# A change to a kernel

A Trainium2 kernel in raw Bass for eight cores. Each change is traced through the code before it is run; then its result is given, and at the end why.

## The inputs

From the reference program:

~~~python
kernel_name = 'mk_seq_postln_d1_jaxref_1024_255f34'
def setup_inputs(seed: int = 0):
    np.random.seed(seed)
    _w = jnp.asarray
    def _L0_attn_setup():
        import jax, jax.numpy as jnp
        import numpy as np
        D_MODEL = 1024
        N_HEADS = 16
        D_HEAD = D_MODEL // N_HEADS
        BLOCK = 128
        B, T = (2, 2048)
        def _flash_attention(Q, K, V, block_size, scale):
            Bb, H, Tt, d = Q.shape
            n_blocks = Tt // block_size
            Kb = K.reshape(Bb, H, n_blocks, block_size, d).transpose(2, 0, 1, 3, 4)
            Vb = V.reshape(Bb, H, n_blocks, block_size, d).transpose(2, 0, 1, 3, 4)
            starts = jnp.arange(n_blocks) * block_size
            q_pos = jnp.arange(Tt)
            def step(carry, xs):
                m, l, acc = carry
                kb, vb, st = xs
                scores = scale * jnp.einsum('bhtd,bhsd->bhts', Q, kb)
                kv_pos = st + jnp.arange(block_size)
                future = kv_pos[None, :] > q_pos[:, None]
                scores = jnp.where(future[None, None], -jnp.inf, scores)
                m_new = jnp.maximum(m, jnp.max(scores, axis=-1, keepdims=True))
                p = jnp.exp(scores - m_new)
                corr = jnp.exp(m - m_new)
                l = corr * l + jnp.sum(p, axis=-1, keepdims=True)
                acc = corr * acc + jnp.einsum('bhts,bhsd->bhtd', p, vb)
                return ((m_new, l, acc), None)
            m0 = jnp.full((Bb, H, Tt, 1), -jnp.inf, dtype=jnp.float32)
            l0 = jnp.zeros((Bb, H, Tt, 1), dtype=jnp.float32)
            a0 = jnp.zeros((Bb, H, Tt, d), dtype=jnp.float32)
            (m, l, acc), _ = jax.lax.scan(step, (m0, l0, a0), (Kb, Vb, starts))
            return acc / jnp.maximum(l, 1e-12)
        key = jax.random.key(seed)
        ks = jax.random.split(key, 5)
        x = jax.random.normal(ks[0], (B, T, D_MODEL), dtype=jnp.float32)
        def init_w(k):
            return jax.random.normal(k, (D_MODEL, D_MODEL), dtype=jnp.float32) / np.sqrt(D_MODEL).astype(np.float32)
        return {'x': x, 'Wq': init_w(ks[1]), 'Wk': init_w(ks[2]), 'Wv': init_w(ks[3]), 'Wo': init_w(ks[4])}
    _L0_attn_in = _L0_attn_setup()
    def _L0_ffn_setup():
        import jax, jax.numpy as jnp
        import numpy as np
        DIM = 1024
        HIDDEN = 3072
        SCALE = 1.0 / 127.0
        def _dequant(w_int, dtype):
            return w_int.astype(dtype) * jnp.asarray(SCALE, dtype)
        key = jax.random.key(seed)
        k_x, k_g, k_u, k_d = jax.random.split(key, 4)
        x = jax.random.normal(k_x, (4, 2048, DIM), dtype=jnp.float32)
        w_gate = jax.random.randint(k_g, (HIDDEN, DIM), -127, 128, dtype=jnp.int32)
        w_up = jax.random.randint(k_u, (HIDDEN, DIM), -127, 128, dtype=jnp.int32)
        w_down = jax.random.randint(k_d, (DIM, HIDDEN), -127, 128, dtype=jnp.int32)
        return {'x': x, 'w_gate': w_gate, 'w_up': w_up, 'w_down': w_down}
    _L0_ffn_in = _L0_ffn_setup()
    _d = {
        "L0_attn_x": _L0_attn_in["x"],
        "L0_attn_Wq": _L0_attn_in["Wq"],
        "L0_attn_Wk": _L0_attn_in["Wk"],
        "L0_attn_Wv": _L0_attn_in["Wv"],
        "L0_attn_Wo": _L0_attn_in["Wo"],
        "L0_ffn_w_gate": _L0_ffn_in["w_gate"],
        "L0_ffn_w_up": _L0_ffn_in["w_up"],
        "L0_ffn_w_down": _L0_ffn_in["w_down"],
    }
    _x0 = _d["L0_attn_x"]
    _d["L0_attn_x"] = jax.random.normal(jax.random.fold_in(jax.random.key(seed), 1), (4, 4096, 1024), dtype=_x0.dtype)
    del _x0
    return _d
~~~

## The kernel

This version passes the check below. Parts that the changes do not touch are left out, as marked.

~~~python
import numpy as np
import ml_dtypes
from contextlib import ExitStack
import concourse.bass as bass
import concourse.mybir as mybir
from concourse.bass_utils import run_bass_kernel_spmd
F32 = mybir.dt.float32
BF16 = mybir.dt.bfloat16
I32 = mybir.dt.int32
AF = mybir.ActivationFunctionType
AX = mybir.AxisListType
ALU = mybir.AluOpType
SBUF_BASE = 16512
FULL_CFG = dict(D=1024, NH=16, DH=64, HID=3072, T=4096, B=4,
                SCALE=0.125, QSCALE=1.0 / 127.0, EPS=1e-5)
# ... lines 16 to 33 left out
    def inc(self, instr, k=1):
        instr.then_inc(self.h, k)
        self.n += k
        return self.n
def wait(engine, sem, value):
    if value > 0:
        engine.wait_ge(sem.h, value)
def bank_steps(g):
    steps = []
    for kb in range(8 * g):
# ... lines 44 to 49 left out
    steps.append(([(own + 2, 256, 256, 0), (oth + 2, 256, 256, 256)], (2, 256)))
    return steps
def build_program(cfg):
    D, NH, HID, T = cfg["D"], cfg["NH"], cfg["HID"], cfg["T"]
    NCH = D // 128
    NHC = HID // 128
    TOWN = T // 2
    NTS = T // 512
    NBANK = TOWN // 512
    NPASS = NH // 2
    NTT = TOWN // 128
# ... lines 61 to 63 left out
    QS = cfg["QSCALE"]
    VW = 4 * 65
    EPS = float(cfg["EPS"])
    nc = bass.Bass("TRN2", target_bir_lowering=False, num_devices=1)
    pe, dve, act, pool, sp_q = nc.tensor, nc.vector, nc.scalar, nc.gpsimd, nc.sync
    xP = nc.dram_tensor("xP", [NTS, 128, NCH * 512], F32, kind="ExternalInput").ap()
    xtok = nc.dram_tensor("xtok", [TOWN, D], F32, kind="ExternalInput").ap()
    wqP = nc.dram_tensor("wqP", [NPASS, 128, NCH * 128], F32, kind="ExternalInput").ap()
    wkP = nc.dram_tensor("wkP", [NPASS, 128, NCH * 128], F32, kind="ExternalInput").ap()
    wvP = nc.dram_tensor("wvP", [NPASS // 2, 128, NCH * 256], F32, kind="ExternalInput").ap()
    woP = nc.dram_tensor("woP", [128, NCH * D], F32, kind="ExternalInput").ap()
    wguP = nc.dram_tensor("wguP", [NHC, 128, 2 * D], I32, kind="ExternalInput").ap()
    wdP = nc.dram_tensor("wdP", [128, NHC * D], I32, kind="ExternalInput").ap()
# ... lines 77 to 79 left out
    yout = nc.dram_tensor("yout", [TOWN, D], F32, kind="ExternalOutput").ap()
    linvd = nc.dram_tensor("linvd", [NPASS * NBANK, 1024], F32, kind="Internal").ap()
    wgub = nc.dram_tensor("wgub", [NHC, 128, 2 * D], BF16, kind="Internal").ap()
    wdb = nc.dram_tensor("wdb", [128, NHC * D], BF16, kind="Internal").ap()
    KB = 1024
    st = ExitStack()
    with st:
# ... lines 87 to 100 left out
        xb = [at_a(f"xb{i}", [128, NCH * 512], BF16) for i in range(NTS)]
        at_a = region(A0)
        x1 = [at_a(f"x1_{t}", [128, D], F32) for t in range(NTT)]
        at_b = region(B0)
        ofm = at_b("ofm", [128, NCH * TOWN], BF16)
        wkq = [at_b(f"wkq{i}", [128, NCH * 128], BF16) for i in range(4)]
        wkb, wqb = [wkq[2], wkq[0]], [wkq[3], wkq[1]]
        wvb = [at_b(f"wvb{i}", [128, NCH * 256], BF16) for i in range(2)]
        at_b = region(B0 + 32 * KB)
        wob = at_b("wob", [128, NCH * D], BF16)
        at_b = region(B0)
        wd = at_b("wd", [128, NHC * D], BF16)
        at_c = region(C0)
        kbuf = [at_c(f"kbuf{i}", [128, T], BF16) for i in range(2)]
        qbuf = [at_c(f"qbuf{i}", [128, TOWN], BF16) for i in range(2)]
        vbuf = [at_c(f"vbuf{i}", [128, 32 * VW], BF16) for i in range(2)]
        at_c = region(C0)
        ybf = [at_c(f"ybf{i}", [128, D], BF16) for i in range(3)]
# ... lines 119 to 124 left out
        wgu = [at_c(f"wgu{i}", [128, 2 * D], BF16) for i in range(NWB)]
# ... lines 126 to 147 left out
        s_pe = Sem(st, nc, "s_pe")
        s_dve = Sem(st, nc, "s_dve")
        s_act = Sem(st, nc, "s_act")
        s_ini = Sem(st, nc, "s_ini")
        s_xb = [Sem(st, nc, f"s_xb{i}") for i in range(NTS)]
        s_wk = [Sem(st, nc, f"s_wk{i}") for i in range(2)]
        s_wq = [Sem(st, nc, f"s_wq{i}") for i in range(2)]
        s_wv = [Sem(st, nc, f"s_wv{i}") for i in range(2)]
# ... lines 156 to 158 left out
        s_wo = Sem(st, nc, "s_wo")
        s_x1 = [Sem(st, nc, f"s_x1{i}") for i in range(4)]
# ... lines 161 to 170 left out
        for i in range(2):
            ones_at = vbuf[i][:, :].rearrange("p (k c) -> p k c", c=65)[:, :, 64:65]
# ... lines 173 to 175 left out
        wk_at, wq_at, wv_at = {}, {}, {}
        def load_wk(p):
            wk_at[p] = s_wk[p % 2].inc(pool.dma_start(wkb[p % 2][:, :], wkP[p]), 16)
        def load_wq(p):
            wq_at[p] = s_wq[p % 2].inc(pool.dma_start(wqb[p % 2][:, :], wqP[p]), 16)
        def load_wv(v):
            wv_at[v] = s_wv[v % 2].inc(pool.dma_start(wvb[v % 2][:, :], wvP[v]), 16)
        def load_x(ts):
            s_xb[ts].inc(pool.dma_start(xb[ts][:, :], xP[ts]), 16)
# ... lines 185 to 187 left out
        load_wv(0)
        for ts in range(1, NTS):
            load_x(ts)
        load_wk(1)
        load_wq(1)
        load_wv(1)
        att_ps = ExitStack()
        sps = [att_ps.enter_context(nc.psum_tensor(f"sps{i}", [128, 1024], F32))
               for i in range(2)]
        ops = att_ps.enter_context(nc.psum_tensor("ops", [65, 1024], F32))
        pp = [att_ps.enter_context(nc.psum_tensor(f"pp{i}", [128, 512], F32))
              for i in range(2)]
        PIECE, LAST, WAITS = 1, 2, 3
        pp_free = [0, 0]
        pp_turn = [0]
        def next_pp():
            i = pp_turn[0] % 2
# ... lines 205 to 210 stand in the diff
            wait(pe, s_wk[p % 2], wk_at[p])
            wait(pe, s_xb[ts], 16)
            for c in range(NCH):
                mm = pe.matmul(pp[i][:, :], wkb[p % 2][:, c * 128:(c + 1) * 128],
                               xb[ts][:, c * 512:(c + 1) * 512],
                               start=(c == 0), stop=(c == NCH - 1))
                if c < NCH - 1:
                    yield 1.0
            s_pe.inc(mm)
            wait(dve, s_pe, s_pe.n)
            s_dve.inc(dve.tensor_copy(kbuf[p % 2][:, ts * 512:(ts + 1) * 512], pp[i][:, :]))
            pp_free[i] = s_dve.n
            k_ready[p] = s_dve.n
            yield 1.0
        def q_group(p, g):
            i = next_pp()
            wait(pe, s_dve, pp_free[i])
            wait(pe, s_wq[p % 2], wq_at[p])
            wait(pe, s_xb[2 * g], 16)
            for c in range(NCH):
                mm = pe.matmul(pp[i][:, :], wqb[p % 2][:, c * 128:(c + 1) * 128],
                               xb[2 * g][:, c * 512:(c + 1) * 512],
                               start=(c == 0), stop=(c == NCH - 1))
                if c < NCH - 1:
                    yield 1.0
            s_pe.inc(mm)
            wait(dve, s_pe, s_pe.n)
            s_dve.inc(dve.tensor_scalar_mul(qbuf[p % 2][:, g * 512:(g + 1) * 512],
                                            pp[i][:, :], cfg["SCALE"]))
            pp_free[i] = s_dve.n
            q_ready[p] = s_dve.n
            yield 1.0
        def v_group(v, ts, half):
            i = next_pp()
            wait(pe, s_dve, pp_free[i])
            wait(pe, s_wv[v % 2], wv_at[v])
            wait(pe, s_xb[ts], 16)
            for b in range(2):
                t0 = (2 * half + b) * 128
                for c in range(NCH):
                    mm = pe.matmul(pp[i][:, b * 256:(b + 1) * 256],
                                   xb[ts][:, c * 512 + t0:c * 512 + t0 + 128],
                                   wvb[v % 2][:, c * 256:(c + 1) * 256],
                                   start=(c == 0), stop=(c == NCH - 1))
                    if b == 0 or c < NCH - 1:
                        yield 0.52
            s_pe.inc(mm)
            wait(dve, s_pe, s_pe.n)
            kb = ts * 4 + half * 2
            dst = vbuf[v % 2][:, kb * VW:(kb + 2) * VW].rearrange(
                "p (k c) -> p k c", c=65)[:, :, 0:64]
            src = pp[i][:, :].rearrange("p (k c) -> p k c", c=64)
            s_dve.inc(dve.tensor_copy(dst, src))
# ... lines 264 to 337 stand in the diff
        act_c = [0]
        e8_free = [0]
        def squares(p, part):
            src = (kbuf[p % 2][:, 0:2048], kbuf[p % 2][:, 2048:4096], qbuf[p % 2][:, :])[part]
            wait(dve, s_dve, max(k_ready[p], q_ready.get(p, 0)))
            wait(dve, s_pe, sq_free[0])
            for h in range(2):
                s_dve.inc(dve.tensor_mul(sq[:, h * 1024:(h + 1) * 1024],
                                         src[:, h * 1024:(h + 1) * 1024],
                                         src[:, h * 1024:(h + 1) * 1024]))
            sq_at[0] = s_dve.n
        def norms(p, part):
            i = next_pp()
            wait(pe, s_dve, max(pp_free[i], sq_at[0], preset))
            for j in range(4):
                mm = pe.matmul(pp[i][32 * j:32 * j + 32, :], onesb[:, :],
                               sq[:, j * 512:(j + 1) * 512], start=True, stop=True)
            s_pe.inc(mm)
            sq_free[0] = s_pe.n
            wait(dve, s_pe, s_pe.n)
            s_dve.inc(dve.reduce_max(red[:, part:part + 1], pp[i][:, :], axis=AX.X))
            pp_free[i] = s_dve.n
            nrm_at[part] = s_dve.n
# ... lines 361 to 369 left out
        def gather_max(p):
            i = next_pp()
            wait(pe, s_dve, max(pp_free[i], sq_at[1]))
            e8_free[0] = s_pe.inc(pe.matmul(pp[i][:, 0:8], onesf[:, :], e8[:, :],
# ... lines 374 to 376 left out
            s_dve.inc(dve.reduce_max(kq[:, 0:2], pp[i][:, 0:8].rearrange(
                "p (a b) -> p a b", a=2), axis=AX.X))
            pp_free[i] = s_dve.n
            sq_at[1] = s_dve.n
        def roots(p):
# ... lines 382 to 386 left out
            c_ready[p] = s_dve.inc(dve.scalar_tensor_tensor(
                cbias[p % 2][:, 0:1], kq[:, 0:1], -1.0, kq[:, 1:2],
                op0=ALU.mult, op1=ALU.mult))
        pending = []
        tick = [0]
        pieces = [(wgub[n], wguP[n]) for n in range(NHC)]
        pieces += [(wdb[:, n * 2 * D:(n + 1) * 2 * D], wdP[:, n * 2 * D:(n + 1) * 2 * D])
                   for n in range(NHC // 2)]
        def convert_piece():
            if pieces:
                to, of = pieces.pop(0)
                wait(pool, s_pe, s_pe.n)
                s_cv.inc(pool.dma_start(to, of), 16)
        def wo_load(n):
            s_wo.inc(pool.dma_start(wob[:, n * D:(n + 1) * D], woP[:, n * D:(n + 1) * D]), 16)
        def x1_load(t, x_done):
            wait(pool, s_pe, x_done)
            s_x1[t // 4].inc(pool.dma_start(x1[t][:, :], xtok[t * 128:(t + 1) * 128, :]), 16)
        def x_done(tiles):
            for k, t in enumerate(range(2 * tiles[0], 2 * tiles[-1] + 2)):
                pending.append((tick[0] + 1 + 3 * k, lambda t=t, n=s_pe.n: x1_load(t, n)))
# ... lines 408 to 457 stand in the diff
            if ts % 2 == 0:
                for _ in q_group(0, ts // 2):
                    pass
            if ts < NTS - 1:
                for h in range(2):
                    for _ in v_group(0, ts, h):
                        pass
            if ts == NTS // 2:
                squares(0, 0)
            if ts == NTS // 2 + 1:
                norms(0, 0)
# ... lines 469 to 479 stand in the diff
        norms(0, 1)
        squares(0, 2)
        for _ in v_group(0, NTS - 1, 1):
# ... lines 483 to 489 stand in the diff
        for p in range(NPASS):
            for g in range(NBANK):
                bs = bank_steps(g)
                for n, (segs, mask) in enumerate(bs):
                    plan.append(dict(p=p, g=g, unit=p * NBANK + g, segs=segs, mask=mask,
                                     first=(n == 0), last=(n == len(bs) - 1),
                                     opens=(g == 0 and n == 0)))
        exp_at = {}
        pt_at = {}
        pv_at = {}
        evac_at = [0]
        wo_ready = {}
        def scores(j):
            s = plan[j]
            p, g = s["p"], s["g"]
            buf = sps[j % 2]
            kt, qt = kbuf[p % 2], qbuf[p % 2]
            if j >= 2:
                wait(pe, s_act, exp_at[j - 2])
            if s["opens"]:
                wait(pe, s_dve, max(k_ready[p], q_ready[p]))
            for kb, q0, w, so in s["segs"]:
                for h in range(2):
                    r = slice(64 * h, 64 * h + 64)
                    mm = pe.matmul(buf[:, h * 512 + so:h * 512 + so + w],
                                   kt[r, kb * 128:kb * 128 + 128],
                                   qt[r, g * 512 + q0:g * 512 + q0 + w],
                                   start=True, stop=True)
            s_pe.inc(mm)
            wait(act, s_pe, s_pe.n)
            if s["opens"]:
                wait(act, s_dve, c_ready[p])
# ... lines 522 to 524 left out
        def masks(j):
            s = plan[j]
            if s["mask"] is None:
                return
            kind, stride = s["mask"]
            wait(dve, s_act, exp_at[j])
            if j == 0:
                wait(dve, s_ini, s_ini.n)
            t = pt[j % NPT][:, :]
            m = mk[:, kind * 512:(kind + 1) * 512]
            if stride == 1:
                tv = t.rearrange("p (h q) -> p h q", h=2)[:, :, 0:128]
                mv_ = m[:, 0:256].rearrange("p (h q) -> p h q", h=2)
            else:
                tv = t.rearrange("p (h b q) -> p h b q", h=2, q=128)[:, :, 0:4:stride // 128, :]
                mv_ = m.rearrange("p (h b q) -> p h b q", h=2, q=128)
            s_dve.inc(dve.tensor_mul(tv, tv, mv_))
            pt_at[j] = (s_dve, s_dve.n)
        def values(j, half_turn, turn_of_heads):
            s = plan[j]
            p = s["p"]
            vt = vbuf[(p // 2) % 2]
            if half_turn == 0:
                wait(pe, pt_at[j][0], pt_at[j][1])
# ... lines 549 to 554 stand in the diff
                    h = half ^ turn_of_heads
                    r = slice(64 * half, 64 * half + 64)
                    c0 = kb * VW + (2 * (p % 2) + h) * 65
                    mm = pe.matmul(ops[:, h * 512 + q0:h * 512 + q0 + w],
                                   vt[r, c0:c0 + 65],
                                   pt[j % NPT][r, h * 512 + so:h * 512 + so + w],
                                   start=(s["first"] and half_turn == 0),
                                   stop=(s["last"] and half_turn == 1),
                                   skip_group_check=True)
            pv_at[j] = s_pe.inc(mm)
# ... lines 565 to 587 left out
        def unit_scale(u):
            k = 0
            p, g = u // NBANK, u % NBANK
            o = ostg[u % NOS]
            wait(dve, s_lb[k], s_lb[k].n)
            for h in range(2):
                s_dve.inc(dve.tensor_mul(
                    ofm[64 * h:64 * h + 64, p * TOWN + g * 512:p * TOWN + g * 512 + 512],
# ... lines 596 to 598 left out
            wo_ready[u] = s_dve.n
        def moments(t, h, ready):
            xv = x1[t][:, h * 512:(h + 1) * 512]
            wait(dve, s_dve, ready)
            s_dve.inc(dve.bn_stats(st6[t % 2][:, 6 * h:6 * h + 6], xv))
        def mean_var(t):
            m = mv[t]
            wait(dve, s_dve, s_dve.n)
            s_dve.inc(dve.bn_aggr(m[:, 0:2], st6[t % 2][:, :]))
            wait(dve, s_dve, s_dve.n)
            return s_dve.inc(dve.tensor_scalar_mul(m[:, 4:5], m[:, 0:1], -1.0))
        ybf_free = [0] * 3
        ybf_at, x1T_at, ln_ready = {}, {}, {}
        early_next = [0]
        over = [False]
        def rstd_early(t):
            m = mv[t]
            wait(act, s_dve, ln_ready[t])
            s_act.inc(act.activation(m[:, 5:6], m[:, 1:2], AF.Ln, bias=epsc[:, 0:1]))
            wait(act, s_act, s_act.n)
            ln_ready[t] = s_act.inc(act.activation(m[:, 2:3], m[:, 5:6], AF.Exp, scale=-0.5))
        def ybf_early(t):
            m = mv[t]
            wait(dve, s_act, ln_ready[t])
            s_dve.inc(dve.tensor_mul(m[:, 3:4], m[:, 4:5], m[:, 2:3]))
            wait(dve, s_dve, s_dve.n)
            wait(dve, s_pe, ybf_free[t % 3])
# ... lines 626 to 663 stand in the diff
            wait(pe, ybf_at[t][0], ybf_at[t][1])
            wait(pe, s_dve, pp_free[i])
            tp = pp[i][:, :].bitcast(BF16)
            for c in range(NCH):
                mm = pe.transpose(tp[:, c * 128:(c + 1) * 128],
                                  ybf[t % 3][:, c * 128:(c + 1) * 128], ident[:, :])
            ybf_free[t % 3] = s_pe.inc(mm)
            wait(dve, s_pe, s_pe.n)
            dst = x1T[g][:, :].rearrange("p (c q) -> p c q", c=NCH)[:, :, k * 128:(k + 1) * 128]
            n = s_dve.inc(dve.tensor_copy(dst, tp.rearrange("p (c q) -> p c q", c=NCH)))
            x1T_at[g] = (s_dve, n)
            pp_free[i] = n
            yield LAST
        def early_tiles():
            while early_next[0] < 8 and not over[0]:
                t = early_next[0]
                if (NPASS - 1) * NBANK + t // 4 not in wo_ready:
# ... lines 681 to 704 stand in the diff
            if done["last"]:
                u = done["unit"]
                unit_out(u, j)
                late = (6, 13) if done["g"] == NBANK - 1 else (8, 18)
                pending.append((tick[0] + late[0], lambda u=u: unit_recip(u)))
                pending.append((tick[0] + late[1], lambda u=u: unit_scale(u)))
                pending.sort(key=lambda e: e[0])
            if done["p"] < NPASS - 1 and j % 13 == 12:
                convert_piece()
            n = j - (NJ - 136)
            if 0 <= n < 48 and n % 8 == 2:
                wait(pool, s_pe, s_pe.n)
                wo_load(2 + n // 8)
            if n in (68, 70):
                wait(pool, s_pe, s_pe.n)
                wo_load((n - 68) // 2)
        NJ = len(plan)
        periods = []
        for first in (j for j in range(NJ) if plan[j]["first"]):
            left = len(bank_steps(plan[first]["g"]))
            parts = -(-left // 3)
            j = first
            for n in range(parts):
                size = -(-left // (parts - n))
                periods.append(list(range(j, j + size)))
                j += size
                left -= size
        periods += [[], []]
        scores(0)
        scores(1)
        begun, fresh = [], []
        for n, now in enumerate(periods):
            heads = n % 2
            tick[0] = now[-1] if now else NJ
# ... lines 739 to 779 stand in the diff
        att_act = s_act.n
        att_dve = s_dve.n
        att_ps.close()
        dps = [[st.enter_context(nc.psum_tensor(f"dps{i}_{h}", [128, 512], F32))
                for h in range(2)] for i in range(2)]
        ups = [st.enter_context(nc.psum_tensor(f"ups{i}", [128, 512], F32)) for i in range(2)]
        gps = st.enter_context(nc.psum_tensor("gps", [128, 512], F32))
        tps = st.enter_context(nc.psum_tensor("tps", [128, 1024], BF16))
        dps_free = [[(s_act, att_act)] * 2, [(s_act, att_act)] * 2]
# ... lines 789 to 798 left out
        def out_proj(t):
            g, i = t // 4, t % 2
            if t % 4 == 0:
                wait(pe, s_dve, max(wo_ready[p * NBANK + g] for p in range(NPASS)))
                if t == 0:
                    wait(pe, s_wo, s_wo.n)
            for h in range(2):
                wait(pe, dps_free[i][h][0], dps_free[i][h][1])
                for kc in range(NCH):
                    mm = pe.matmul(dps[i][h][:, :],
                                   ofm[:, kc * TOWN + t * 128:kc * TOWN + t * 128 + 128],
                                   wob[:, kc * D + h * 512:kc * D + h * 512 + 512],
                                   start=(kc == 0), stop=(kc == NCH - 1))
                s_pe.inc(mm)
                wait(dve, s_pe, s_pe.n)
                if h == 0:
                    wait(dve, s_x1[t // 4], s_x1[t // 4].n)
                xv = x1[t][:, h * 512:(h + 1) * 512]
                s_dve.inc(dve.tensor_add(xv, dps[i][h][:, :], xv))
                dps_free[i][h] = (s_dve, s_dve.n)
                moments(t, h, s_dve.n)
            ln_ready[t] = mean_var(t)
        def normalised(t):
            rstd_shift(t, ln_ready[t])
            wait(act, s_pe, ybf_free[t % 3])
            n = s_act.inc(act.activation(ybf[t % 3][:, :], x1[t][:, :], AF.Identity,
                                         bias=mv[t][:, 3:4], scale=mv[t][:, 2:3]))
            ybf_at[t] = (s_act, n)
        def turn(t):
            g, k = t // 4, t % 4
            wait(pe, ybf_at[t][0], ybf_at[t][1])
            wait(pe, tps_free[0][0], tps_free[0][1])
            for c in range(NCH):
                mm = pe.transpose(tps[:, c * 128:(c + 1) * 128],
                                  ybf[t % 3][:, c * 128:(c + 1) * 128], ident[:, :])
            ybf_free[t % 3] = s_pe.inc(mm)
            wait(act, s_pe, s_pe.n)
            dst = x1T[g][:, :].rearrange("p (c q) -> p c q", c=NCH)[:, :, k * 128:(k + 1) * 128]
            src = tps[:, :].rearrange("p (c q) -> p c q", c=NCH)
            x1T_at[g] = (s_act, s_act.inc(act.copy(dst, src)))
# ... lines 839 to 842 left out
        def load_wgu():
            n = wgu_next[0]
            if n >= NBANK * NHC:
# ... lines 846 to 851 left out
        def load_wd():
            n = wd_next[0]
            if n < 6:
                s_wd[n].inc(pool.dma_start(wd[:, n * 4 * D:(n + 1) * 4 * D],
                                           wdb[:, n * 4 * D:(n + 1) * 4 * D]), 16)
                wd_next[0] += 1
        wait(pool, s_cv, s_cv.n)
        for _ in range(NWB):
            load_wgu()
        first_late = early_next[0]
        turned = max(first_late - 1, 0)
        for t in range(first_late, NTT):
            if t == first_late + 1:
                settle(NJ + 6)
            if t == NTT - 4:
                settle(NJ + 100)
            out_proj(t)
            while turned <= t - 2:
# ... lines 870 to 879 left out
        def gate_up(g):
            xt = x1T[g]
            wait(pe, x1T_at[g][0], x1T_at[g][1])
            for hc in range(NHC):
# ... lines 884 to 888 left out
                if n == 0:
                    wait(pe, s_dve, max(pp_free))
                for c in range(NCH):
                    mm = pe.matmul(gps[:, :], wgu[i][:, c * 128:(c + 1) * 128],
                                   xt[:, c * 512:(c + 1) * 512],
                                   start=(c == 0), stop=(c == NCH - 1))
                g_done = s_pe.inc(mm)
                wait(pe, s_dve, ups_free[j])
                for c in range(NCH):
                    mm = pe.matmul(ups[j][:, :], wgu[i][:, D + c * 128:D + (c + 1) * 128],
                                   xt[:, c * 512:(c + 1) * 512],
                                   start=(c == 0), stop=(c == NCH - 1))
                wgu_free[i] = s_pe.inc(mm)
# ... lines 902 to 915 left out
        def finish_tile(t):
            rstd_shift(t, ln2_ready[t])
            if t == NTT - 1:
                both = s_act.n
                s_act.inc(act.activation(x1[t][:, 0:512], x1[t][:, 0:512], AF.Identity,
                                         bias=mv[t][:, 3:4], scale=mv[t][:, 2:3]))
                wait(sp_q, s_act, s_act.n)
                s_out.inc(sp_q.dma_start(yout[t * 128:(t + 1) * 128, 0:512],
                                         x1[t][:, 0:512]), 16)
                wait(dve, s_act, both)
                s_dve.inc(dve.tensor_scalar(x1[t][:, 512:D], x1[t][:, 512:D], mv[t][:, 2:3],
                                            mv[t][:, 3:4], ALU.mult, ALU.add))
                wait(sp_q, s_dve, s_dve.n)
                s_out.inc(sp_q.dma_start(yout[t * 128:(t + 1) * 128, 512:D],
# ... lines 930 to 935 left out
        def down(g):
            preload_table_set(nc, "natural_log_exp_and_others")
            for k in range(4):
                t = 4 * g + k
                i = t % 2
                for h in range(2):
                    wait(pe, dps_free[i][h][0], dps_free[i][h][1])
                    for hc in range(NHC):
# ... lines 944 to 947 left out
                        mm = pe.matmul(dps[i][h][:, :],
# ... lines 949 to 953 left out
                    xv = x1[t][:, h * 512:(h + 1) * 512]
                    wait(dve, ybf_at[t][0], ybf_at[t][1])
# ... lines 956 to 974 left out
def make_core_inputs(cfg, x, wq, wk, wv, wo, wg, wu, wd):
    bf = ml_dtypes.bfloat16
    tril = np.triu(np.ones((128, 128), np.float32))
    D, HID, T = cfg["D"], cfg["HID"], cfg["T"]
# ... lines 979 to 997 left out
    for c in range(2 * cfg["B"]):
        b, H = c // 2, c % 2
        cols = np.concatenate([np.arange(g * 128, (g + 1) * 128) for g in _own_blocks(cfg, H)])
# ... lines 1001 to 1011 left out
def assemble_output(cfg, results):
    T, D, B = cfg["T"], cfg["D"], cfg["B"]
    out = np.empty((B, T, D), np.float32)
    for c, r in enumerate(results):
        b, H = c // 2, c % 2
        cols = np.concatenate([np.arange(g * 128, (g + 1) * 128) for g in _own_blocks(cfg, H)])
        out[b, cols, :] = np.asarray(r["yout"])
    return out
def kernel(L0_attn_x, L0_attn_Wq, L0_attn_Wk, L0_attn_Wv, L0_attn_Wo,
           L0_ffn_w_gate, L0_ffn_w_up, L0_ffn_w_down):
    cfg = FULL_CFG
# ... lines 1023 to 1031 left out
    return assemble_output(cfg, res.results)
~~~

## The check

Each version is built for the chip and then run in the instruction-level simulator with its race detector on. The run must end, and the outputs must be finite and agree with the reference within bounds. A version can fail by a data race, a semaphore race, a deadlock, NaN or inf, wrong values, a read of memory that it has not written, or a refusal by the build. The simulator fills memory that was never written with NaN and refuses most reads of bytes that still belong to an earlier tile. The race detector takes semaphore waits and drains, with what follows from them, as order. Queue order serves between TensorE's matmuls and transposes, except in the row-tile case below; on another engine it does not order a compute instruction's write after an earlier compute instruction's read, whatever the distance. It also counts as data races, when nothing orders them, two engines on one PSUM bank and 32-partition quadrant, reads included; two matmuls from different row tiles of one tiling mode into one bank and quadrant; and two Pool instructions in which different Q7 cores both read or both write the same 16 partitions, the cores being counted from each operand's start partition. A wait on an engine's compute instruction covers its earlier compute instructions. Most reads of SBUF or PSUM bytes last written under another tensor's name are refused, padding included.

## Change 1, to the kernel above

~~~diff
--- before.py
+++ after.py
@@ -205,6 +205,7 @@
             pp_turn[0] += 1
             return i
         k_ready, q_ready, v_ready, c_ready = {}, {}, {}, {}
+        v_done = {0: 2 * NTS}
         def k_group(p, ts):
             i = next_pp()
             wait(pe, s_dve, pp_free[i])
@@ -264,74 +265,73 @@
             pp_free[i] = s_dve.n
             v_ready[v] = s_dve.n
             yield 0.52
-        def halves(outs, lhs, rhs, turns, first, last):
-            for half in range(2):
-                n = half ^ turns
-                r = slice(64 * half, 64 * half + 64)
-                mm = pe.matmul(outs[n], lhs[n][r, :], rhs[n][r, :], start=first, stop=last,
-                               skip_group_check=True)
-            return mm
-        def kq_pair(w, w_sem, w_value, tiles, evacuate):
-            for i in range(2):
+        opened = [None]
+        def turn_on(new):
+            old = opened[0]
+            if new is not None:
+                i = next_pp()
                 wait(pe, s_dve, pp_free[i])
-                wait(pe, s_xb[tiles[i]], 16)
-            wait(pe, w_sem, w_value)
-            for turns in range(2):
-                if turns == 1:
-                    wait(pe, s_pe, flipped)
-                for c in range(NCH):
-                    wc = w[:, c * 128:(c + 1) * 128]
-                    mm = halves([pp[0][:, :], pp[1][:, :]], [wc, wc],
-                                [xb[t][:, c * 512:(c + 1) * 512] for t in tiles],
-                                turns, turns == 0 and c == 0, turns == 1 and c == NCH - 1)
+                for sem, value in new["waits"]:
+                    wait(pe, sem, value)
+                new["bank"] = i
+            if old is not None:
+                wait(pe, s_pe, old["began"])
+            for c in range(NCH):
+                for group, r in ((new, slice(0, 64)), (old, slice(64, 128))):
+                    if group is None:
+                        continue
+                    mms = group["mms"]
+                    each = len(mms) // NCH
+                    for n in range(c * each, (c + 1) * each):
+                        cols, lhs, rhs = mms[n]
+                        mm = pe.matmul(pp[group["bank"]][:, cols], lhs[r, :], rhs[r, :],
+                                       start=(group is new and n == 0),
+                                       stop=(group is old and n == len(mms) - 1),
+                                       skip_group_check=True)
                     if c == NCH - 1:
-                        flipped = s_pe.inc(mm)
-                        if turns == 1:
-                            for i in range(2):
-                                wait(dve, s_pe, flipped)
-                                pp_free[i] = evacuate(i)
-                    if c % 4 == 3:
-                        yield PIECE
-        def k_pair(p, ts):
-            def evacuate(i):
+                        group["began"] = s_pe.inc(mm)
+                if c == NCH - 1 and old is not None:
+                    wait(dve, s_pe, old["began"])
+                    pp_free[old["bank"]] = old["finish"](pp[old["bank"]])
+                if c == NCH - 1:
+                    opened[0] = new
+                if c % 4 == 3:
+                    yield PIECE
+        def k_begin(p, ts):
+            def finish(bank):
                 k_ready[p] = s_dve.inc(dve.tensor_copy(
-                    kbuf[p % 2][:, (ts + i) * 512:(ts + i + 1) * 512], pp[i][:, :]))
+                    kbuf[p % 2][:, ts * 512:(ts + 1) * 512], bank[:, :]))
                 return s_dve.n
-            return kq_pair(wkb[p % 2], s_wk[p % 2], wk_at[p], (ts, ts + 1), evacuate)
-        def q_pair(p, g):
-            def evacuate(i):
+            w = wkb[p % 2]
+            mms = [(slice(0, 512), w[:, c * 128:(c + 1) * 128],
+                    xb[ts][:, c * 512:(c + 1) * 512]) for c in range(NCH)]
+            return turn_on(dict(mms=mms, finish=finish,
+                                waits=[(s_xb[ts], 16), (s_wk[p % 2], wk_at[p])]))
+        def q_begin(p, g):
+            def finish(bank):
                 q_ready[p] = s_dve.inc(dve.tensor_scalar_mul(
-                    qbuf[p % 2][:, (g + i) * 512:(g + i + 1) * 512], pp[i][:, :], cfg["SCALE"]))
+                    qbuf[p % 2][:, g * 512:(g + 1) * 512], bank[:, :], cfg["SCALE"]))
                 return s_dve.n
-            return kq_pair(wqb[p % 2], s_wq[p % 2], wq_at[p], (2 * g, 2 * g + 2), evacuate)
-        def v_quad(v, ts):
-            for i in range(2):
-                wait(pe, s_dve, pp_free[i])
-            wait(pe, s_xb[ts], 16)
-            wait(pe, s_wv[v % 2], wv_at[v])
-            for turns in range(2):
-                if turns == 1:
-                    wait(pe, s_pe, flipped)
-                for b in range(2):
-                    for c in range(NCH):
-                        wc = wvb[v % 2][:, c * 256:(c + 1) * 256]
-                        t0 = [c * 512 + (2 * i + b) * 128 for i in range(2)]
-                        mm = halves([pp[i][:, b * 256:(b + 1) * 256] for i in range(2)],
-                                    [xb[ts][:, t:t + 128] for t in t0], [wc, wc], turns,
-                                    turns == 0 and b == 0 and c == 0,
-                                    turns == 1 and c == NCH - 1)
-                    if b == 1:
-                        flipped = s_pe.inc(mm)
-                        if turns == 1:
-                            for i in range(2):
-                                wait(dve, s_pe, flipped)
-                                kb = ts * 4 + i * 2
-                                dst = vbuf[v % 2][:, kb * VW:(kb + 2) * VW].rearrange(
-                                    "p (k c) -> p k c", c=65)[:, :, 0:64]
-                                src = pp[i][:, :].rearrange("p (k c) -> p k c", c=64)
-                                pp_free[i] = s_dve.inc(dve.tensor_copy(dst, src))
-                            v_ready[v] = s_dve.n
-                    yield PIECE
+            w = wqb[p % 2]
+            mms = [(slice(0, 512), w[:, c * 128:(c + 1) * 128],
+                    xb[2 * g][:, c * 512:(c + 1) * 512]) for c in range(NCH)]
+            return turn_on(dict(mms=mms, finish=finish,
+                                waits=[(s_xb[2 * g], 16), (s_wq[p % 2], wq_at[p])]))
+        def v_begin(v, ts, half):
+            def finish(bank):
+                kb = ts * 4 + half * 2
+                dst = vbuf[v % 2][:, kb * VW:(kb + 2) * VW].rearrange(
+                    "p (k c) -> p k c", c=65)[:, :, 0:64]
+                src = bank[:, :].rearrange("p (k c) -> p k c", c=64)
+                v_ready[v] = s_dve.inc(dve.tensor_copy(dst, src))
+                v_done[v] = v_done.get(v, 0) + 1
+                return s_dve.n
+            mms = [(slice(b * 256, b * 256 + 256),
+                    xb[ts][:, c * 512 + (2 * half + b) * 128:c * 512 + (2 * half + b) * 128 + 128],
+                    wvb[v % 2][:, c * 256:(c + 1) * 256])
+                   for b in range(2) for c in range(NCH)]
+            return turn_on(dict(mms=mms, finish=finish,
+                                waits=[(s_xb[ts], 16), (s_wv[v % 2], wv_at[v])]))
         sq_free = [0]
         sq_at = [0, 0]
         nrm_at = [0, 0, 0]
@@ -408,50 +408,61 @@
             pending.sort(key=lambda e: e[0])
         def filler(p):
             n = p + 1
-            if n >= NPASS:
-                return
             v = (p + 2) // 2
-            tiles = []
+            groups = []
             if 2 * v < NPASS:
                 lo = 0 if p % 2 == 0 else NTS // 2
-                tiles = list(range(lo, lo + NTS // 2))
-            def some_values():
-                if tiles:
-                    yield from v_quad(v, tiles.pop(0))
-            yield from k_pair(n, 0)
-            yield from k_pair(n, 2)
+                groups = [(v, ts, h) for ts in range(lo, lo + NTS // 2) for h in range(2)]
+            def some_values(count):
+                for _ in range(count):
+                    if groups:
+                        yield from v_begin(*groups.pop(0))
+            yield from k_begin(n, 0)
+            if p % 2 == 0 and 0 < v < NPASS // 2:
+                wait(pool, s_pe, s_pe.n)
+                load_wv(v)
+            for ts in (1, 2, 3):
+                yield from k_begin(n, ts)
+            yield from q_begin(n, 0)
             squares(n, 0)
-            yield from q_pair(n, 0)
+            yield from q_begin(n, 1)
+            norms(n, 0)
+            yield LAST
+            yield from k_begin(n, 4)
             if n == NPASS - 1:
                 x_done(range(0, 4))
-            norms(n, 0)
+            for ts in (5, 6, 7):
+                yield from k_begin(n, ts)
+            yield from q_begin(n, 2)
+            squares(n, 1)
+            yield from q_begin(n, 3)
+            norms(n, 1)
             yield LAST
-            yield from k_pair(n, 4)
-            yield from k_pair(n, 6)
-            squares(n, 1)
-            yield from q_pair(n, 2)
+            if groups:
+                yield from some_values(1)
+            else:
+                yield from turn_on(None)
+            squares(n, 2)
             if n == NPASS - 1:
                 x_done(range(4, 8))
             if n + 2 < NPASS:
                 wait(pool, s_pe, s_pe.n)
                 load_wk(n + 2)
                 load_wq(n + 2)
-            norms(n, 1)
-            squares(n, 2)
-            yield LAST
-            yield from some_values()
+            yield from some_values(2)
             norms(n, 2)
             spread(n)
             yield LAST
-            yield from some_values()
+            yield from some_values(1)
             gather_max(n)
             yield LAST
-            yield from some_values()
+            yield from some_values(1)
             roots(n)
-            yield from some_values()
-            if p % 2 == 1 and v + 1 < NPASS // 2:
-                wait(pool, s_pe, s_pe.n)
-                load_wv(v + 1)
+            yield from some_values(3)
+        def fillers():
+            for p in range(NPASS - 1):
+                yield from filler(p)
+            yield from early_tiles()
         for ts in range(NTS):
             for _ in k_group(0, ts):
                 pass
@@ -469,11 +480,12 @@
         wait(pool, s_pe, s_pe.n)
         load_wk(2)
         load_wq(2)
-        work = filler(0)
+        work = fillers()
         def fill(pieces_now):
             for _ in range(pieces_now):
                 if next(work, None) != PIECE:
-                    return
+                    return False
+            return True
         squares(0, 1)
         for _ in v_group(0, NTS - 1, 0):
             pass
@@ -483,7 +495,7 @@
             pass
         norms(0, 2)
         spread(0)
-        fill(4)
+        fill(2)
         gather_max(0)
         roots(0)
         plan = []
@@ -549,6 +561,8 @@
                 if s["first"]:
                     wait(pe, s_dve, evac_at[0])
                 if s["opens"]:
+                    while v_done[p // 2] < 2 * NTS:
+                        next(work)
                     wait(pe, s_dve, v_ready[p // 2])
             for kb, q0, w, so in s["segs"]:
                 for half in range(2):
@@ -626,38 +640,27 @@
             n = s_dve.inc(dve.tensor_scalar(ybf[t % 3][:, :], x1[t][:, :], m[:, 2:3], m[:, 3:4],
                                             ALU.mult, ALU.add))
             ybf_at[t] = (s_dve, n)
-        def early_tile(t):
+        def early_half(t, h):
             g = t // 4
-            for i in range(2):
-                wait(pe, s_dve, pp_free[i])
-            if t % 4 == 0:
-                wait(pe, s_dve, max(wo_ready[p * NBANK + g] for p in range(NPASS)))
-                wait(pe, s_wo, s_wo.n)
-            for turns in range(2):
-                if turns == 1:
-                    wait(pe, s_pe, flipped)
-                for kc in range(NCH):
-                    ot = ofm[:, kc * TOWN + t * 128:kc * TOWN + t * 128 + 128]
-                    mm = halves([pp[0][:, :], pp[1][:, :]], [ot, ot],
-                                [wob[:, kc * D + h * 512:kc * D + h * 512 + 512]
-                                 for h in range(2)],
-                                turns, turns == 0 and kc == 0, turns == 1 and kc == NCH - 1)
-                    if kc == NCH - 1:
-                        flipped = s_pe.inc(mm)
-                        if turns == 1:
-                            wait(dve, s_pe, flipped)
-                            wait(dve, s_x1[g], 64)
-                            for h in range(2):
-                                xv = x1[t][:, h * 512:(h + 1) * 512]
-                                pp_free[h] = s_dve.inc(dve.tensor_add(xv, pp[h][:, :], xv))
-                            for h in range(2):
-                                moments(t, h, pp_free[h])
-                    if kc % 4 == 3:
-                        yield PIECE
-            ln_ready[t] = mean_var(t)
-            pending.append((tick[0] + 3, lambda: rstd_early(t)))
-            pending.append((tick[0] + 5, lambda: ybf_early(t)))
-            pending.sort(key=lambda e: e[0])
+            def finish(bank):
+                if h == 0:
+                    wait(dve, s_x1[g], 64)
+                xv = x1[t][:, h * 512:(h + 1) * 512]
+                free = s_dve.inc(dve.tensor_add(xv, bank[:, :], xv))
+                moments(t, h, free)
+                if h == 1:
+                    ln_ready[t] = mean_var(t)
+                    pending.append((tick[0] + 3, lambda: rstd_early(t)))
+                    pending.append((tick[0] + 5, lambda: ybf_early(t)))
+                    pending.sort(key=lambda e: e[0])
+                return free
+            waits = []
+            if t % 4 == 0 and h == 0:
+                waits = [(s_dve, max(wo_ready[p * NBANK + g] for p in range(NPASS))),
+                         (s_wo, s_wo.n)]
+            mms = [(slice(0, 512), ofm[:, kc * TOWN + t * 128:kc * TOWN + t * 128 + 128],
+                    wob[:, kc * D + h * 512:kc * D + h * 512 + 512]) for kc in range(NCH)]
+            return turn_on(dict(mms=mms, finish=finish, waits=waits))
         def early_turn(t):
             g, k = t // 4, t % 4
             i = next_pp()
@@ -681,24 +684,25 @@
                     yield WAITS
                     continue
                 early_next[0] += 1
-                yield from early_tile(t)
-                if t > 0:
-                    while t - 1 not in ybf_at:
-                        yield WAITS
-                    yield from early_turn(t - 1)
+                yield from early_half(t, 0)
+                yield from early_half(t, 1)
+                if t > 1:
+                    yield from turned_early(t - 2)
+            yield from turn_on(None)
+            if early_next[0] > 1:
+                yield from turned_early(early_next[0] - 2)
+        def turned_early(t):
+            while t not in ybf_at:
+                yield WAITS
+            yield from early_turn(t)
         def settle(now):
             while pending and pending[0][0] <= now:
                 pending.pop(0)[1]()
         def look_ahead(j):
-            nonlocal work
             if j >= NJ:
                 return
-            s = plan[j]
-            if s["opens"] and j > 0:
-                for _ in work:
-                    pass
-                p = s["p"]
-                work = filler(p) if p < NPASS - 1 else early_tiles()
+            while plan[j]["p"] not in c_ready:
+                next(work)
             scores(j)
         def finished(j):
             done = plan[j]
@@ -739,41 +743,47 @@
             new_bank = bool(fresh) and plan[fresh[0]]["first"] and fresh[0] > 0
             if begun:
                 wait(pe, s_pe, pv_at[begun[-1]])
-            for j in begun[:1]:
-                values(j, 1, heads)
-                finished(j)
-            for j in now[:1]:
-                look_ahead(j + 2)
-                masks(j)
-            for j in begun[1:]:
-                values(j, 1, heads)
-                finished(j)
-            if not new_bank:
-                for j in fresh[:1]:
+            pieces_now = 2
+            if now and plan[now[0]]["p"] == NPASS - 2 and not new_bank and n % 8 != 4:
+                pieces_now = 1
+            def seconds(steps):
+                for j in steps:
+                    values(j, 1, heads)
+                    finished(j)
+            def firsts(steps):
+                for j in steps:
                     values(j, 0, heads)
-            for j in now[1:2]:
-                look_ahead(j + 2)
-                masks(j)
-            if not new_bank:
-                for j in fresh[1:]:
-                    values(j, 0, heads)
-                for j in now[2:]:
+            def following(steps):
+                for j in steps:
                     look_ahead(j + 2)
                     masks(j)
-            settle(tick[0])
-            fill(1 if now and plan[now[0]]["p"] == NPASS - 2 and not new_bank else 2)
             if new_bank:
-                for j in fresh[:1]:
-                    values(j, 0, heads)
-                for j in now[2:]:
-                    look_ahead(j + 2)
-                    masks(j)
-                for j in fresh[1:]:
-                    values(j, 0, heads)
+                seconds(begun)
+                following(now[:1])
+                settle(tick[0])
+                more = fill(1)
+                following(now[1:2])
+                if more and pieces_now > 1:
+                    fill(1)
+                firsts(fresh[:1])
+                following(now[2:])
+                firsts(fresh[1:])
+            else:
+                seconds(begun[:2])
+                following(now[:1])
+                seconds(begun[2:])
+                firsts(fresh[:2])
+                following(now[1:-1])
+                firsts(fresh[2:])
+                settle(tick[0])
+                more = fill(1)
+                following(now[1:][-1:])
+                if more and pieces_now > 1:
+                    fill(1)
             begun, fresh = fresh, now
         over[0] = True
-        for cost in work:
-            if cost == WAITS:
+        for got in work:
+            if got == WAITS:
                 settle(NJ + 5)
         settle(NJ + 5)
         att_pe = s_pe.n
~~~

### Trace

1. The hunks in order.
 - (a) Adds `v_done = {0: 2 * NTS}`, a build-time counter.
 - (b) Replaces `halves`, `kq_pair`, `k_pair`, `q_pair` and `v_quad` with `opened`, `turn_on`, `k_begin`, `q_begin` and `v_begin`. It touches `pp[0]`, `pp[1]`, `pp_free`, `s_pe`, `s_dve`, kbuf, qbuf, vbuf and the weight slots.
 - (c) Rewrites `filler`, which places `norms`, `gather_max`, `squares` and the loads among the new groups, and adds `fillers()`.
 - (d) Makes `work` one generator; `fill` returns a bool.
 - (e) `fill(4)` becomes `fill(2)` ahead of `gather_max(0)`.
 - (f) `values` drains `work` until `v_done[p // 2]` reaches 16.
 - (g) `early_tile` becomes `early_half`, with `turned_early` (ofm, wob, x1, pp).
 - (h) `look_ahead` drains until `c_ready` holds the pass.
 - (i) The order inside a period is rearranged.

2. The counter in (a) and (f). For v = 1, `filler(0)` builds ts 0..3 with two halves, 8 groups, and `filler(1)` has v = 3 // 2 = 1 with ts 4..7, 8 more. Each `finish` adds 1, giving 16 = `2 * NTS` with NTS = 8. `some_values` is called with 1+2+1+1+3 = 8, so every group begins. The last one is finished by the next filler's `k_begin(n, 0)`. The loop in `values` therefore ends, and `v_done[0]` starts at 16. No hang here.

3. `turn_on` with two groups, in the intended case. The new group multiplies rows 0..63 into `pp[group["bank"]]` and the old one multiplies rows 64..127 into its own bank, alternating per chunk. K = 64 at start partitions 0 and 64 means two row tiles. The Trainium skill's PSUM page states that two TensorE writes from different row tiles of one tiling mode into one bank and quadrant collide, and that software must keep them apart. The half-turn within one group is covered by `wait(pe, s_pe, old["began"])`. The pairing itself has no wait between the two groups inside the `for c` loop, so it depends entirely on `new["bank"] != old["bank"]`. What guarantees that?

4. The bank comes from `i = next_pp()`, which is `i = pp_turn[0] % 2`, then `pp_turn[0] += 1`, `return i`. Nothing in it consults `opened[0]`. With consecutive `turn_on` calls the banks alternate: say k(1,0) takes b and k(1,1) would take 1-b. With the old group still open, the guarantee holds only while the other callers draw no turn, or an even number, between two openings.

5. Other callers: `norms` has `i = next_pp()`, as do `gather_max` and `early_turn`. The removed pairs used `pp[0]` and `pp[1]` by index and closed both before returning, so those callers never met a half-finished bank. Now a group stays open across them. Is a call ever made an odd number of times between two openings?

6. First trips in the prologue. `norms(0, 2)`, `spread(0)`, then `fill(2)`. `k_begin(1, 0)` draws bank b, with old = None. After c = 3 it yields PIECE. At c = 7 it increments `s_pe`, stores `opened[0] = new`, and yields PIECE. `fill(2)` ends there, with rows 0..63 of k(1,0) summed in bank b and rows 64..127 missing. Then `gather_max(0)` draws 1-b, writes `pp[1-b][:, 0:8]` and reduces it. That access is clean. `roots(0)` follows; a few of its lines are left out, so step 7 takes a place that does not pass through them.

7. Inside `filler`: `yield from q_begin(n, 1)`, `norms(n, 0)`, `yield LAST`, `yield from k_begin(n, 4)`. Take n = 1 and let q(1,1) open in bank b. The whole body of `norms` is printed and draws exactly one turn, 1-b. `k_begin(1, 4)` then draws b again. Now `new["bank"] == old["bank"] == b`. Between `norms` and `k_begin` only `yield LAST` stands; outside the generator the printed scores and values use `sps` and `ops`, and masks uses `pt` and `mk`. `unit_recip` and part of `unit_out` are left out, but nothing printed shows them drawing a turn. The same pattern repeats at `norms(n, 1)`, `norms(n, 2)` and `gather_max(n)`, for all seven fillers.

8. Do the waits close it? `wait(pe, s_dve, pp_free[i])` uses `pp_free[b]`, set by the evacuation before q(1,1) opened, since `pp_free[old["bank"]]` is assigned only in `finish`. It is already met and says nothing about the open group. `wait(pe, s_pe, old["began"])` orders q's first half before this turn only. Then c = 0 issues k(1,4) rows 0..63 into `pp[b]` with `start=True`, directly followed by q(1,1) rows 64..127 into `pp[b]` with start False. No wait separates them. Both cover 128 partitions and 512 columns of one bank, in different row tiles of one mode. Queue order does not serve across row tiles, so this is an unordered pair on every schedule.

9. The values suffer as well. By the skill's PSUM page `first_mm` clears the bank's written bits and its matmul overwrites, so q(1,1)'s first half is lost and its second half adds onto k's product. `finish` copies that mixture into qbuf as finite numbers. The collision happens before that copy, so it is met first.

10. DVE against PE at that turn: within c = 7 the new matmul precedes the old one, whose `s_pe` increment the DVE awaits; the next `turn_on` draws the other bank and has not touched b. Its T1 half does go to b, though, while `finish` for q(1,1) reads b. Here `pp_free[b]` is updated but the new turn waits on the other bank's value only, so PE may write bank b during the DVE read. This is a second possible race from the same cause.

11. Loads in (c). `load_wv(v)` stands after `k_begin(n, 0)` has finished the last v group, behind `wait(pool, s_pe, s_pe.n)`. The p = 0 call reloads slot 1 and `wv_at[1]` becomes 32, with no reader of it yet. `load_wk(n + 2)` and `load_wq(n + 2)` follow the turn that closes q(n,3), so both are ordered.

12. Early tiles in (g): `early_turn` draws a turn while `early_half(t, 1)` is open, so the next `early_half` lands in the open bank too, the same fault again. In (h), `roots(n)` sets `c_ready[n]` in each filler, so `next(work)` stops in time. The order in (i) keeps `wait(pe, s_pe, pv_at[begun[-1]])` ahead of the second halves of values.

13. Weighing: the certain fault is the shared bank after any single `next_pp()` by `norms` or `gather_max`, most likely met first at `k_begin(1, 1)` after the prologue's `gather_max(0)`. Two row tiles write one bank and quadrant without order, and wrong values would follow behind it. No deadlock or build refusal was found. The forecast is a data race on a PSUM bank.

Verdict before the run: it fails with a data race (chance of passing: 4 in 100).

### Result

The version failed with a data race.

~~~text
PsumBankConflict: PSUM bank conflict (core 0): PE WRITE(pp1) and the earlier PE WRITE(pp1) both use PSUM bank 7, partitions 0-31, and nothing orders them: the earlier instruction is PE instruction #386 and engine PE is only synchronized with PE instructions through #377. PSUM collision: two Tensor Engine matmuls from different row tiles (stationary operands at SBUF partitions 0 and 64, tiling mode 64x128) write the same PSUM bank quadrant (partitions 0-127 and 0-127) without ordering. The PE array runs different row tiles of one tiling mode concurrently; on trn2 this is NRT error 1004 (PSUM_COLLISION) at 4 or more fp32 columns per matmul and silently wrong sums at 1-2 columns.
Prior Instruction I-755 :  PE Matmult out=[dt.float32@pp1_set:[[512, 128], [1, 512]]] in=[dt.bfloat16@xb1_44_set:[[4096, 64], [1, 512]], dt.bfloat16@wkq0_68_set:[[1024, 64], [1, 128]]] start_tensor_calc=True stop_tensor_calc=False tile_size=(64, 128) tile_position=(0, 0) 
Current Instruction I-756 :  PE Matmult out=[dt.float32@pp1_set:[[512, 128], [1, 512]]] in=[dt.bfloat16@xb0_43_set+262144:[[4096, 64], [1, 512]], dt.bfloat16@wkq0_68_set+65536:[[1024, 64], [1, 128]]] start_tensor_calc=False stop_tensor_calc=False tile_size=(64, 128) tile_position=(64, 0) 
~~~

## Trying a fix

Steps 6, 7 and 13 found it: I-755 (`xb1`, rows 0-63) and I-756 (`xb0`, rows 64-127) share `pp1`, bank 7, after `gather_max(0)`. `next_pp` must avoid the open bank for every caller. Separately, `filler(0)` reloads `wvb[1]`, unordered after the prologue's `load_wv(1)`; that reload goes too.

~~~diff
--- before.py
+++ after.py
@@ -203,5 +203,7 @@
         def next_pp():
             i = pp_turn[0] % 2
-            pp_turn[0] += 1
+            if opened[0] is not None:
+                i = 1 - opened[0]["bank"]
+            pp_turn[0] = i + 1
             return i
         k_ready, q_ready, v_ready, c_ready = {}, {}, {}, {}
@@ -419,5 +421,5 @@
                         yield from v_begin(*groups.pop(0))
             yield from k_begin(n, 0)
-            if p % 2 == 0 and 0 < v < NPASS // 2:
+            if p % 2 == 0 and 1 < v < NPASS // 2:
                 wait(pool, s_pe, s_pe.n)
                 load_wv(v)
~~~

With a group open, `norms`, `gather_max`, `early_turn` and the next `turn_on` all take the other bank, each behind its `pp_free`. These calls fall between whole turns, so the third user never meets two live banks. The piece count is unchanged. The remaining risk is the single generator running ahead of the scores that still read kbuf or qbuf, or a left-out line; 20 turns and four `LAST` pieces appear to fit a pass. Chance of passing: 80 in 100.

The patched version passed the check.

The pass confirms the bank choice and shows no further fault; the patched version was not run on a chip. It cures the fault and keeps the interleaved groups. A group that follows a helper waits for the DVE read of that helper's bank. It also drops the p = 0 reload; no run tested that hunk alone, so the second race is not proven. "20 turns and four `LAST` pieces" holds for six fillers: `filler(6)` has 13 turns. Whether they fit a pass rests on left-out lines of `bank_steps`.

## Why change 1 failed

The rule that decides is that matmuls from different row tiles of one tiling mode may not write one PSUM bank and quadrant unordered; the message states it, and so does the Trainium skill's PSUM page. Before the change each pair filled both banks and flipped its halves behind a wait on `flipped`, and both were evacuated before a helper drew a bank. A chip would be harmed: the skill reports error 1004, and `start=True` of the new group also discards the old half sum.

The trace in hindsight. The forecast was right. Steps 3 to 6 and 8 decided it, and step 13 named the very place, `k_begin(1, 1)` after `gather_max(0)`.

Step 7 is false in "for all seven fillers": for `norms(n, 1)`, `norms(n, 2)` and `gather_max(n)` it holds in six. At p = 6 `groups` is empty, `turn_on(None)` draws no bank, and the two later helpers meet no open group; `norms(7, 1)` still does, but no new group opens after it while q(7,3) is open. Step 13's "after any single `next_pp()`" is too wide for the same reason.

Step 11 missed that the p = 0 `load_wv(1)` writes `wvb[1]` again, with only an `s_pe` wait and, in the printed lines, none on the prologue load's `s_wv[1]`: likely a second race, which the message does not show. The patched version drops that load.

Step 10's DVE read against PE write and step 12's early-tile clash follow from the same draw; the patched version has neither. Step 6 left the left-out lines of `roots` open; the message settles that bank.

To carry over. When accumulation groups are made to stay open across calls and interleave in two row tiles, list every caller of the bank rotation between two openings and check that neither a helper nor the new group can receive the open group's bank.
